# A change to a kernel

A Trainium2 kernel in raw Bass. Each change is traced through the code before it is run; then its result is given, and at the end why.

## The inputs

The reference program's inputs, by name, type and shape:

~~~text
L0_attn_x: float32 [2, 1024, 128]
L0_attn_Wq: float32 [128, 1024]
L0_attn_Wkv: float32 [128, 2048]
L0_attn_Wo: float32 [1024, 128]
L0_attn_bo: float32 [128]
L0_attn_rel_emb: float32 [32, 16]
L0_ffn_gate_w: float32 [8, 128]
L0_ffn_w1: float32 [8, 128, 256]
L0_ffn_w2: float32 [8, 256, 128]
L0_ffn_w3: float32 [8, 128, 256]
L1_attn_ln_gamma: float32 [128]
L1_attn_ln_beta: float32 [128]
L1_attn_light_qkv_w: float32 [128, 1536]
L1_attn_light_out_w: float32 [512, 128]
L1_attn_q_route_tok: float32 [128]
L1_attn_kv_route_tok: float32 [128]
L1_attn_heavy_gamma: float32 [128]
L1_attn_heavy_q_w: float32 [128, 512]
L1_attn_heavy_kv_w: float32 [8, 128, 128]
L1_attn_heavy_null_kv: float32 [2, 8, 64]
L1_attn_heavy_out_w: float32 [512, 128]
L1_attn_null_q_token: float32 [128]
L1_ffn_w_gate: float32 [352, 128]
L1_ffn_w_up: float32 [352, 128]
L1_ffn_w_down: float32 [128, 352]
~~~

## The kernel

This version passes the check below. Parts that the changes do not touch are left out, as marked.

~~~python
import math
from contextlib import ExitStack
import concourse.bass as bass
from concourse import mybir
FP32 = mybir.dt.float32
FP16 = mybir.dt.float16
I32 = mybir.dt.int32
ALU = mybir.AluOpType
ACT = mybir.ActivationFunctionType
AX = mybir.AxisListType
ds = bass.ds
P = 128
BATCH, SEQ, DIM = 2, 1024, 128
TOKENS = BATCH * SEQ
TILES = TOKENS // P
TPB = SEQ // P
BANK = 512
LN_EPS = 1e-5
DH = 64
L0_HEADS, L0_PAIRS = 16, 8
BUCKETS = 32
TABLE_W = (2 * TPB - 1) * P
EXPERTS, HIDDEN = 8, 256
L1_HEADS, L1_PAIRS = 8, 4
WINDOW = 64
MASKED = -1e30
SLOTS = 128
ROPE = DH // 2
class Shared:
    pass
def toeplitz_rows(vec, head):
    row = vec[ds(head, 1), 0:TABLE_W]
    return bass.AP(row.tensor, row.offset, [[1, P], [1, TABLE_W]])
# ... lines 34 to 82 stand in the diff
        std = held.enter_context(nc.sbuf_tensor(f"{name}_std", [P, TILES], FP32))
# ... lines 84 to 124 stand in the diff
                    else:
# ... lines 126 to 137 stand in the diff
    KB = SEQ // P
    UNITS = L0_PAIRS * BATCH
    PER_STEP = 4
    LOOK, RING = 3, 4
    PROJ = 6
    STACK_DMAS = [(h, row, n, src) for h in range(2)
                  for row, n, src in ((0, 0, 0), (1, 0, 1), (0, 1, 2), (1, 1, 2), (0, 2, 3), (1, 2, 3))]
    STACKED = 16 * len(STACK_DMAS)
    sem = nc.alloc_semaphore
    weights_in, tables_in = [sem(f"w_in{i}") for i in range(2)], [sem(f"table_in{i}") for i in range(2)]
# ... lines 148 to 154 left out
    with ExitStack() as held:
        W = held.enter_context(nc.sbuf_tensor("w_qkv", [P, 2, 3, P], FP32))
        table = held.enter_context(nc.sbuf_tensor("bias_table", [P, 2, 2, TABLE_W], FP32))
        parts = held.enter_context(nc.sbuf_tensor("qk_parts", [P, 4, SEQ], FP16))
        stacked = held.enter_context(nc.sbuf_tensor("qk_stacked", [P, 2, 2, 3, SEQ], FP16))
        vT = held.enter_context(nc.sbuf_tensor("vT", [P, BANK], FP32))
        v = held.enter_context(nc.sbuf_tensor("v", [P, 2, KB, P], FP32))
        probs = held.enter_context(nc.sbuf_tensor("probs", [P, RING, SEQ], FP32))
        neg_max = held.enter_context(nc.sbuf_tensor("neg_max", [P, RING], FP32))
        sums = held.enter_context(nc.sbuf_tensor("row_sums", [P, RING], FP32))
        inv = held.enter_context(nc.sbuf_tensor("row_inv", [P, RING], FP32))
        probsT = held.enter_context(nc.sbuf_tensor("probsT", [P, 2, 2, KB, GQ], FP32))
        scores = held.enter_context(nc.psum_tensor("scores", [P, 2, SEQ], FP32))
        turned = held.enter_context(nc.psum_tensor("turned", [P, SEQ], FP32))
        out_ps = held.enter_context(nc.psum_tensor("out_ps", [P, BANK], FP32))
        proj = held.enter_context(nc.psum_tensor("proj", [P, BANK], FP32))
        block = held.enter_context(nc.Block())
# ... lines 172 to 175 left out
        def _(sp):
            def load(pair, parity):
                for n, src in enumerate((Wq[:, ds(pair * P, P)], Wkv[:, ds(pair * P, P)],
                                         Wkv[:, ds(L0_HEADS * DH + pair * P, P)])):
                    sp.dma_start(W[:, parity, n, :], src).then_inc(weights_in[parity], 16)
                for h in range(2):
                    sp.dma_start(table[:, parity, h, :],
                                 toeplitz_rows(S.bias_vec, 2 * pair + h)).then_inc(tables_in[parity], 16)
            def stack(u, b):
                sp.wait_ge(proj_copied, PROJ * u + 4)
                for h, row, n, src in STACK_DMAS:
                    sp.dma_start(stacked[row * DH:(row + 1) * DH, b, h, n, :],
                                 parts[h * DH:(h + 1) * DH, src, :]).then_inc(parts_stacked, 16)
# ... lines 189 to 192 left out
            with sp.Fori(1, L0_PAIRS // 2) as it:
                for parity in range(2):
                    pair = 2 * it + parity
                    stack(BATCH * (pair - 1), 0)
                    sp.wait_ge(biased, (pair - 1) * BATCH * ROWS)
# ... lines 198 to 300 left out
        def _(dve):
            def bias_max(u, parity, r):
# ... lines 303 to 311 left out
                dve.tensor_tensor_reduce(probs[:, r % RING, :], scores[:, r % 2, :], table[:, parity, h, left:left + SEQ],
                                         -1.0, 3e38, ALU.add, ALU.min, neg_max[:, r % RING:r % RING + 1]).then_inc(biased, 1)
            def copy_projection(u, b, n):
# ... lines 315 to 319 left out
                if which < 2:
                    scale = DH ** -0.5 if which == 0 else 1.0
                    dve.tensor_scalar(parts[:, 2 * which, cols], proj[:, :], scale, None, ALU.mult).then_inc(high_ready, 1)
# ... lines 323 to 332 left out
            def invert_sum(u, r):
                R = ROWS * u + r
                dve.wait_ge(exp_done, R + 1)
                dve.reciprocal(inv[:, r % RING:r % RING + 1], sums[:, r % RING:r % RING + 1]).then_inc(sums_inverted, 1)
# ... lines 337 to 389 left out
        def _(pool):
            def scale(u, r):
                pool.wait_ge(sums_inverted, ROWS * u + r + 1)
                pool.tensor_tensor(probs[:, r % RING, :], probs[:, r % RING, :],
                                   inv[:, r % RING:r % RING + 1].broadcast_to([P, SEQ]), ALU.mult).then_inc(probs_scaled, 1)
            for r in range(ROWS):
                scale(0, r)
            with pool.Fori(1, UNITS) as u:
                for r in range(ROWS):
                    scale(u, r)
        @block.scalar
        def _(act):
            def exponent(u, r):
# ... lines 403 to 406 left out
                act.activation(probs[:, r % RING, :], probs[:, r % RING, :], ACT.Exp, bias=neg_max[:, r % RING:r % RING + 1],
                               scale=-1.0, accum_out=sums[:, r % RING:r % RING + 1]).then_inc(exp_done, 1)
            def copy_turned(u, r):
# ... lines 410 to 414 left out
                act.activation(probsT[:, g % 2, h, :, (qt % 2) * P:(qt % 2 + 1) * P],
                               turned[:, :].rearrange("p (a b) -> p a b", b=P), ACT.Copy).then_inc(turned_copied, 1)
# ... lines 417 to 420 left out
                        exponent(u, r + LOOK - 1)
                    elif not last_unit:
                        exponent(u + 1, r + LOOK - 1 - ROWS)
            for r in range(LOOK - 1):
                exponent(0, r)
            unit(0, False)
# ... lines 427 to 462 stand in the diff
    STEPS = EXPERTS * CHUNKS
    sem = nc.alloc_semaphore
    gate_in, logits_ready, logits_copied = sem("gate_in"), sem("logits_ready"), sem("logits_copied")
    chain, shifted, exped, weights_ready = sem("router_chain"), sem("router_shifted"), sem("router_exp"), sem("router_done")
    w_in = [sem(f"expert_in{i}") for i in range(2)]
    hidden_ready, silu_done, gated = sem("hidden_ready"), sem("silu_done"), sem("hidden_gated")
    y_ready, added = sem("expert_out_ready"), sem("expert_added")
    with ExitStack() as held:
        gateT = held.enter_context(nc.sbuf_tensor("gateT", [P, EXPERTS], FP32))
        logits = held.enter_context(nc.sbuf_tensor("logits", [P, TILES, EXPERTS], FP32))
        top = held.enter_context(nc.sbuf_tensor("route_max", [P, TILES], FP32))
# ... lines 474 to 476 left out
        inv = held.enter_context(nc.sbuf_tensor("route_inv", [P, TILES], FP32))
# ... lines 478 to 482 left out
        w2s = held.enter_context(nc.sbuf_tensor("w2s", [P, 2, HALVES, DIM], FP32))
        silu = held.enter_context(nc.sbuf_tensor("silu", [P, HALVES, BANK], FP32))
        hidden = held.enter_context(nc.sbuf_tensor("hidden", [P, 2, HALVES, BANK], FP32))
        logits_ps = held.enter_context(nc.psum_tensor("logits_ps", [P, BANK], FP32))
        hidden_ps = held.enter_context(nc.psum_tensor("hidden_ps", [P, HALVES, 2, BANK], FP32))
        y_ps = held.enter_context(nc.psum_tensor("y_ps", [P, 2, BANK], FP32))
        block = held.enter_context(nc.Block())
        @block.sync
        def _(sp):
            def load(e, parity):
                for n, w in enumerate((w1, w3)):
                    sp.dma_start(w13[:, parity, n, :], w[ds(e, 1), :, :].rearrange("e p n -> p (e n)")).then_inc(w_in[parity], 16)
                sp.dma_start(w2s[:, parity, :, :],
                             w2[ds(e, 1), :, :].rearrange("e (a p) n -> p (e a) n", p=P)).then_inc(w_in[parity], 16)
            sp.dma_start(gateT[:, :], gate_w.rearrange("e d -> d e"), allow_slow_non_contiguous=True).then_inc(gate_in, 16)
            load(0, 0)
            load(1, 1)
            with sp.Fori(0, EXPERTS // 2 - 1) as it:
                for parity in range(2):
                    sp.wait_ge(y_ready, CHUNKS * (2 * it + parity + 1))
                    load(2 * it + 2 + parity, parity)
        @block.tensor
        def _(pe):
# ... lines 506 to 510 left out
            def up(k, j, half):
                parity, c = (j // CHUNKS) % 2, j % CHUNKS
                if c == 0 and half == 0:
                    pe.wait_ge(w_in[parity], 48 * (k // (2 * CHUNKS) + 1))
# ... lines 515 to 520 left out
            def down(k, j):
                parity = (j // CHUNKS) % 2
                pe.wait_ge(gated, HALVES * k + HALVES)
                if not (isinstance(k, int) and k < 2):
                    pe.wait_ge(added, k - 1)
# ... lines 526 to 542 left out
        def _(act):
            act.wait_ge(shifted, 1)
            act.activation(expd[:, :, :], shift[:, :, :], ACT.Exp).then_inc(exped, 1)
            def step(k, half):
                act.wait_ge(hidden_ready, HALVES * k + half + 1)
                if not (isinstance(k, int) and k == 0):
                    act.wait_ge(gated, HALVES * (k - 1) + half + 1)
                act.activation(silu[:, half, :], hidden_ps[:, half, 0, :], ACT.Silu).then_inc(silu_done, 1)
            def steps(k0):
                for j in range(PER_LOOP):
                    for half in range(HALVES):
                        step(k0 + j, half)
            steps(0)
            with act.Fori(1, EXPERTS // 2) as it:
                steps(PER_LOOP * it)
        @block.vector
        def _(dve):
# ... lines 560 to 567 left out
            dve.tensor_tensor(shift[:, :, :], logits[:, :, :], top[:, :, None].broadcast_to([P, TILES, EXPERTS]),
                              ALU.subtract).then_inc(shifted, 1)
# ... lines 570 to 589 left out
            def add(k, j, e):
# ... lines 591 to 609 left out
def window_attention(nc, S, qkv_w):
# ... lines 611 to 614 left out
    KW, PADDED = P + 2 * PAD, SEQ + 2 * PAD
    VB = PADDED // P
    UNITS = L1_PAIRS * BATCH
    LOOK, RING = 3, 4
    PROJ, V_PARTS = 6, 3
    sem = nc.alloc_semaphore
    w_in, projected, proj_copied = sem("lw_in"), sem("l_projected"), sem("l_proj_copied")
# ... lines 622 to 624 left out
    inverted, scaled = sem("l_sums_inverted"), sem("l_probs_scaled")
# ... lines 626 to 629 left out
    with ExitStack() as held:
# ... lines 631 to 640 left out
        sums = held.enter_context(nc.sbuf_tensor("l_sums", [P, RING, 2], FP32))
        inv = held.enter_context(nc.sbuf_tensor("l_inv", [P, RING, 2], FP32))
        probsT = held.enter_context(nc.sbuf_tensor("l_probsT", [P, 2, 2, 2, P], FP32))
        scores = held.enter_context(nc.psum_tensor("l_scores", [P, 2, BANK], FP32))
        turned = held.enter_context(nc.psum_tensor("l_turned_ps", [P, BANK], FP32))
# ... lines 646 to 648 left out
        block = held.enter_context(nc.Block())
# ... lines 650 to 656 left out
        def _(sp):
            def load(pair):
                for n in range(3):
                    sp.dma_start(W[:, n, :], qkv_w[:, ds(n * L1_HEADS * DH + pair * P, P)]).then_inc(w_in, 16)
            load(0)
            sp.wait_ge(projected, BATCH * PROJ)
            load(1)
            sp.wait_ge(R.scored, 1)
            sp.dma_start(S.score_dram.rearrange("r (j c) -> (r j) c", c=R.SUB), R.e[:, :]).then_inc(R.hops, 16)
            sp.wait_ge(R.hops, R.SCORE_OUT)
            sp.dma_start(R.score4[:, :], S.score_dram).then_inc(R.hops, 16)
            sp.dma_start(R.left[:, 0, :], S.score_dram).then_inc(R.hops, 16)
            with sp.Fori(2, L1_PAIRS) as pair:
                sp.wait_ge(projected, BATCH * PROJ * pair)
                load(pair)
        @block.gpsimd
        def _(pool):
# ... lines 674 to 680 left out
            pool.affine_select(out=masks[:, :, :], in_=masks[:, :, :], compare_op=ALU.is_ge, fill=MASKED, base=0,
                               pattern=[[0, 3], [1, KW]], channel_multiplier=-1).then_inc(mask_link, 1)
            pool.wait_ge(mask_link, 1)
            pool.affine_select(out=masks[:, :, :], in_=masks[:, :, :], compare_op=ALU.is_ge, fill=MASKED,
                               base=2 * WINDOW, pattern=[[0, 3], [-1, KW]], channel_multiplier=1).then_inc(mask_link, 1)
# ... lines 686 to 688 left out
            def scale(u, r):
                step = ROWS * u + r
                pool.wait_ge(inverted, step + 1)
                if not zero_or(step - RING + 1):
                    pool.wait_ge(turned_ready, step - RING + 1)
                pool.tensor_tensor(probs_n[:, r % RING, :, :], probs[:, r % RING, :, :],
                                   inv[:, r % RING, :, None].broadcast_to([P, 2, KW]), ALU.mult).then_inc(scaled, 1)
# ... lines 696 to 797 left out
        def _(dve):
# ... lines 799 to 835 left out
            def descend(n):
# ... lines 837 to 840 left out
                if n + 2 < len(R.temps):
                    dve.tensor_scalar(R.relu[:, :], R.s[:, :], R.a[:, :], 0.0, ALU.add, ALU.max)
                    link(dve.scalar_tensor_tensor(R.m[:, :], R.a[:, :], -1.0, R.smax[:, :], ALU.mult, ALU.min))
                    dve.scalar_tensor_tensor(R.w[:, :], R.s[:, :], R.m[:, :], R.relu[:, :], ALU.subtract,
                                             ALU.subtract).then_inc(R.shifted, 1)
                else:
                    dve.tensor_scalar(R.w[:, :], R.s[:, :], R.a[:, :], 0.0, ALU.add, ALU.min).then_inc(R.shifted, 1)
# ... lines 848 to 887 left out
        def _(act):
            def exponent(u, r):
                step = ROWS * u + r
                act.wait_ge(masked, step + 1)
                if not zero_or(step - RING + 1):
                    act.wait_ge(scaled, step - RING + 1)
                    act.wait_ge(inverted, step - RING + 1)
# ... lines 895 to 922 left out
            def exponentials(n):
                act.wait_ge(R.shifted, n + 1)
                if n + 1 < len(R.temps):
                    act.activation(R.e[:, :], R.w[:, :], ACT.Exp, scale=1.0 / R.temps[n], accum_out=R.part[:, :]).then_inc(R.expd, 1)
                else:
                    act.activation(R.e[:, :], R.w[:, :], ACT.Exp, scale=1.0 / R.temps[n]).then_inc(R.scored, 1)
# ... lines 929 to 951 left out
            exponent(0, 1)
            for b in range(BATCH):
                unit(b, b, False, DESCENT[b])
            exponentials(len(R.temps) - 1)
            with act.Fori(1, L1_PAIRS - 1) as pair:
                for b in range(BATCH):
# ... lines 958 to 997 stand in the diff
    LOGK = math.log(SLOTS * 9.0 / 8.0)
    S_OUT, S_IN, SCORE_OUT, SCORE_IN, RANK_OUT, RANK_IN = 16, 48, 64, 96, 112, 144
    def __init__(self, nc, held):
        cur, self.temps = 4.0, []
        for _ in range(20):
            self.temps.append(max(cur, 0.03))
            cur = max(cur * 0.7, 0.03)
        self.temps.append(cur)
        sem = nc.alloc_semaphore
# ... lines 1007 to 1010 left out
        def tensor(name, *shape):
            return held.enter_context(nc.sbuf_tensor(name, list(shape), FP32))
        self.s4, self.s = tensor("s4", self.ROWS, SEQ), tensor("s128", P, self.SUB)
# ... lines 1014 to 1018 left out
        self.score4, self.left = tensor("score4", self.ROWS, SEQ), tensor("left4", self.ROWS, 2, SEQ)
        self.best8 = tensor("best8", self.ROWS, 8)
def add_scaled_log(dve, link, work, dst, value, factor, base):
# ... lines 1022 to 1024 left out
    dve.tensor_scalar(above, m, math.sqrt(2.0), None, ALU.add)
    link(dve.tensor_scalar(below, m, math.sqrt(2.0), 2.0 * factor, ALU.subtract, ALU.mult))
    link(dve.reciprocal(m, above))
    dve.tensor_scalar(k.bitcast(I32), bits, 23, None, ALU.logical_shift_right)
    link(dve.tensor_tensor(v, below, m, ALU.mult))
    dve.tensor_scalar(k, k.bitcast(I32), -126.5, factor * math.log(2.0), ALU.add, ALU.mult)
    link(dve.tensor_tensor(v2, v, v, ALU.mult))
    unit = (2.0 * factor) ** 2
    dve.tensor_tensor(k, k, base, ALU.add)
    link(dve.tensor_scalar(series, v2, 1.0 / (9.0 * unit ** 4), 1.0 / (7.0 * unit ** 3), ALU.mult, ALU.add))
# ... lines 1035 to 1041 stand in the diff
        self.tok_in, self.s_ready, self.s_copied = sem("tok_in"), sem("s_ready"), sem("s_copied")
        self.blocks_ready, self.blocks_copied = sem("blocks_ready"), sem("blocks_copied")
        self.own_link, self.gb_in = sem("own_link"), sem("ln_gb_in")
        self.toks = held.enter_context(nc.sbuf_tensor("toks", [P, 2], FP32))
        self.s_rows = held.enter_context(nc.sbuf_tensor("s_rows", [2, TOKENS], FP32))
        self.s_ps = held.enter_context(nc.psum_tensor("s_ps", [2, 3, BANK], FP32))
        self.blocks_ps = held.enter_context(nc.psum_tensor("blocks_ps", [P, BANK], FP32))
    def sync(self, sp):
        R, S, a = self.S.route, self.S, self.a
        for n, name in enumerate(("L1_attn_q_route_tok", "L1_attn_kv_route_tok")):
            sp.dma_start(self.toks[:, n:n + 1], a[name].rearrange("(p o) -> p o", o=1)).then_inc(self.tok_in, 16)
        for n, name in enumerate(("L1_attn_ln_gamma", "L1_attn_ln_beta")):
            sp.dma_start(self.gb[:, n:n + 1], a[name].rearrange("(p o) -> p o", o=1)).then_inc(self.gb_in, 16)
        sp.wait_ge(self.s_copied, 4)
        sp.dma_start(S.s_dram, self.s_rows[:, :]).then_inc(R.hops, 16)
        sp.wait_ge(R.hops, R.S_OUT)
        sp.dma_start(R.s[:, :], S.s_dram.rearrange("r (j c) -> (r j) c", c=R.SUB)).then_inc(R.hops, 16)
        sp.dma_start(R.s4[:, :], S.s_dram.rearrange("r (b n) -> (r b) n", b=BATCH)).then_inc(R.hops, 16)
    def gpsimd(self, pool):
        R = self.S.route
        pool.memset(R.own4[:, :], 1.0).then_inc(self.own_link, 1)
        pool.wait_ge(self.own_link, 1)
        pool.affine_select(out=R.own4[:, :], in_=R.own4[:, :], compare_op=ALU.is_ge, fill=0.0, base=0,
                           pattern=[[1, P]], channel_multiplier=-R.SUB).then_inc(self.own_link, 1)
        pool.wait_ge(self.own_link, 2)
        pool.affine_select(out=R.own4[:, :], in_=R.own4[:, :], compare_op=ALU.is_ge, fill=0.0, base=R.SUB - 1,
                           pattern=[[-1, P]], channel_multiplier=R.SUB).then_inc(R.own_ready, 1)
    def tensor(self, pe):
        R, S = self.S.route, self.S
        pe.wait_ge(self.tok_in, 32)
        for c in range(4):
            if c == 3:
                pe.wait_ge(self.s_copied, 1)
            pe.matmul(self.s_ps[:, c % 3, :], self.toks[:, :], S.XT[:, c * BANK:(c + 1) * BANK],
                      start=True, stop=True).then_inc(self.s_ready, 1)
        pe.wait_ge(R.own_ready, 1)
        pe.matmul(self.blocks_ps[:, 0:P], R.own4[:, :], R.own4[:, :], start=True, stop=True).then_inc(self.blocks_ready, 1)
    def vector(self, dve):
        R = self.S.route
        for c in range(4):
            dve.wait_ge(self.s_ready, c + 1)
            dve.tensor_copy(self.s_rows[:, c * BANK:(c + 1) * BANK], self.s_ps[:, c % 3, :]).then_inc(self.s_copied, 1)
        dve.wait_ge(self.blocks_ready, 1)
        dve.tensor_copy(R.same_row[:, :], self.blocks_ps[:, 0:P]).then_inc(self.blocks_copied, 1)
    def scalar(self, act):
        act.wait_ge(self.gb_in, 32)
def route_slots(nc, S, a):
    R = S.route
    ROWS = R.ROWS
    sem = nc.alloc_semaphore
    hops, chain, iota_ready, ranked = R.hops, sem("slots_chain"), sem("iota_ready"), sem("ranked")
    columns_ready, places_in = sem("columns_ready"), sem("places_in")
    wo_in, light_ready, light_added = sem("lwo_in"), sem("light_out_ready"), sem("light_added")
    last_left = R.left[:, R.ROUNDS % 2, :]
    with ExitStack() as held:
# ... lines 1097 to 1105 left out
        wo = held.enter_context(nc.sbuf_tensor("lwo", [P, L1_PAIRS, DIM], FP32))
        light_ps = held.enter_context(nc.psum_tensor("light_ps", [P, TILES // 4, BANK], FP32))
        col_ps = held.enter_context(nc.psum_tensor("col_ps", [P, TPB, 2, ROWS], FP32))
        block = held.enter_context(nc.Block())
        @block.sync
        def _(sp):
            sp.dma_start(wo[:, :, :], a["L1_attn_light_out_w"].rearrange("(a p) n -> p a n", p=P)).then_inc(wo_in, 16)
            for b in range(BATCH):
                sp.dma_start(S.src[:, b * TPB:(b + 1) * TPB, DIM:DIM + 2 * ROPE],
                             a["rope_table"].rearrange("(i p) n -> p i n", p=P)).then_inc(places_in, 16)
            sp.wait_ge(ranked, 1)
            sp.dma_start(S.rank_dram, slot4[:, :]).then_inc(hops, 16)
            sp.wait_ge(hops, R.RANK_OUT)
            for b in range(BATCH):
                sp.dma_start(slot_rows[:, b, :], S.rank_dram[b, :].partition_broadcast(P)).then_inc(hops, 16)
            sp.wait_ge(places_in, 32)
        @block.gpsimd
        def _(pool):
            pool.memset(ones4[:, :], 1.0).then_inc(iota_ready, 1)
            pool.iota(number[:, :], pattern=[[1, SLOTS]], base=1, channel_multiplier=0,
                      allow_small_or_imprecise_dtypes=True).then_inc(iota_ready, 1)
            pool.iota(slot_of_p[:, :], pattern=[[1, 1]], base=1, channel_multiplier=1,
                      allow_small_or_imprecise_dtypes=True).then_inc(iota_ready, 1)
        @block.tensor
        def _(pe):
# ... lines 1131 to 1136 left out
            pe.wait_ge(wo_in, 16)
# ... lines 1138 to 1146 left out
        def _(dve):
# ... lines 1148 to 1157 left out
            dve.tensor_tensor(slot4[:, :], place[:, :], chosen[:, :], ALU.mult).then_inc(ranked, 1)
# ... lines 1159 to 1167 left out
            def add_light(g):
                dve.wait_ge(light_ready, g + 1)
                rows = S.X[:, 4 * g:4 * g + 4, :].rearrange("p a b -> p (a b)")
# ... lines 1171 to 1178 left out
def routed_attention(nc, S, a):
# ... lines 1180 to 1183 left out
    sem = nc.alloc_semaphore
    w_in, picked, picked_copied = sem("h_in"), sem("h_picked"), sem("h_picked_copied")
    kvw_turned, kvw_copied, chain, nv_ready = sem("kvw_turned"), sem("kvw_copied"), sem("h_chain"), sem("null_v_ready")
    squared, rooted, normed, xs_turned, xs_copied = sem("h_squared"), sem("h_rooted"), sem("h_normed"), sem("h_xs_turned"), sem("h_xs_copied")
# ... lines 1188 to 1192 left out
    with ExitStack() as held:
# ... lines 1194 to 1196 left out
        wo = held.enter_context(nc.sbuf_tensor("h_wo", [P, L1_PAIRS, DIM], FP32))
        gamma = held.enter_context(nc.sbuf_tensor("h_gamma", [P, 1], FP32))
# ... lines 1199 to 1215 left out
        top = held.enter_context(nc.sbuf_tensor("h_top", [P, L1_HEADS], FP32))
# ... lines 1217 to 1219 left out
        inv = held.enter_context(nc.sbuf_tensor("h_inv", [P, L1_HEADS], FP32))
# ... lines 1221 to 1225 left out
        ps = held.enter_context(nc.psum_tensor("h_ps", [P, 8, BANK], FP32))
        block = held.enter_context(nc.Block())
# ... lines 1228 to 1245 left out
        def _(pool):
            pool.wait_ge(w_in, 176)
            pool.affine_select(out=null_v_diag[:, :, :], in_=null_v[:, None, :].broadcast_to([L1_HEADS, L1_HEADS, DH]),
                               compare_op=ALU.is_equal, fill=0.0, base=0, pattern=[[-1, L1_HEADS], [0, DH]],
                               channel_multiplier=1).then_inc(nv_ready, 1)
        @block.tensor
        def _(pe):
# ... lines 1253 to 1287 left out
            def scores(b):
# ... lines 1289 to 1292 left out
                for n, h in enumerate(ORDER):
                    rows = slice((h % 2) * DH, (h % 2 + 1) * DH)
# ... lines 1295 to 1336 left out
        def _(act):
# ... lines 1338 to 1344 left out
            act.activation(xsT[:, :, :].rearrange("p a b -> p (a b)"), ps[:, 6, :], ACT.Copy,
                           scale=gamma[:, 0:1]).then_inc(xs_copied, 1)
# ... lines 1347 to 1455 left out
def fp4_scale_and_round(dve, link, first_wait, work, src):
    top, inv, y, expo, scale, magic, rounded = work
    shape = [src.shape[0], src.shape[1], 16]
    link(dve.tensor_reduce(top, src, AX.X, ALU.max, apply_absolute_value=True))
# ... lines 1460 to 1467 left out
def fp4_ffn(nc, S, w_gate, w_up, w_down, out):
# ... lines 1469 to 1473 left out
    GT = 2
    GROUPS, GC = TILES // GT, GT * P
    HALF = TILES // 2 * DIM
    X0, GATE_UP, DOWN, X1, JOBS = range(5)
    LINKS = 7
    sem = nc.alloc_semaphore
    w_in, chain, rounded_ready, unshifted, rounded_done = sem("f_in"), sem("f_chain"), sem("f_rounded"), sem("f_unshifted"), sem("f_job_done")
    w_turned, w_copied, x_turned, x_copied = sem("f_w_turned"), sem("f_w_copied"), sem("f_x_turned"), sem("f_x_copied")
    picked, up_ready, silu_done, gated = sem("f_x_picked"), sem("f_up"), sem("f_silu"), sem("f_gated")
    h_turned, h_copied, y_ready, added, stored = sem("f_h_turned"), sem("f_h_copied"), sem("f_y"), sem("f_added"), sem("stored")
    with ExitStack() as held:
# ... lines 1485 to 1492 left out
        scale = held.enter_context(nc.sbuf_tensor("f_scale", [P, 2, HALF // 16], FP32))
        magic = held.enter_context(nc.sbuf_tensor("f_magic", [P, 2, HALF], FP32))
        rounded = held.enter_context(nc.sbuf_tensor("f_rounded_y", [P, 2, HALF], FP32))
# ... lines 1496 to 1503 left out
        h_ps = held.enter_context(nc.psum_tensor("f_h_ps", [P, GT, BANK], FP32))
        y_ps = held.enter_context(nc.psum_tensor("f_y_ps", [P, 2, BANK], FP32))
        block = held.enter_context(nc.Block())
# ... lines 1507 to 1518 left out
        def _(sp):
            for n, w in enumerate((w_gate, w_up)):
                sp.dma_start(wraw[:, n, :, :], w.rearrange("(m p) d -> p m d", p=WROWS)).then_inc(w_in, 16)
            sp.dma_start(wdraw[:, :], w_down).then_inc(w_in, 16)
            for part in range(4):
                n = TILES // 4
                sp.wait_ge(added, n // GT * (part + 1))
                b, lo = part // 2, part % 2 * n * P
                sp.dma_start(out[b, lo:lo + n * P, :].rearrange("(i p) d -> p i d", p=P),
                             S.X[:, part * n:(part + 1) * n, :]).then_inc(stored, 16)
            sp.wait_ge(stored, 64)
# ... lines 1530 to 1592 left out
        def _(act):
# ... lines 1594 to 1609 left out
            for m, (lo, rows) in enumerate(HB):
                act.activation(wdT[0:rows, m, :], up_ps[0:rows, 0, 1, m * P:(m + 1) * P], ACT.Copy).then_inc(w_copied, 1)
# ... lines 1612 to 1641 left out
        def _(pool):
            def finish(j, rows, cols, ring, dst):
                top, inv, y, expo, scales, shift, value = work(rows, cols, ring)
                pool.wait_ge(rounded_ready, j + 1)
                pool.tensor_tensor(value, value, shift, ALU.subtract).then_inc(unshifted, 1)
                pool.wait_ge(unshifted, j + 1)
                pool.tensor_tensor(blocks(dst), value, scales[:, :, None].broadcast_to([rows, cols // 16, 16]),
                                   ALU.mult).then_inc(rounded_done, 1)
# ... lines 1650 to 1661 left out
        def _(dve):
            def begin(j, rows, cols, ring, src):
# ... lines 1664 to 1671 left out
                fp4_scale_and_round(dve, link, first_wait, work(rows, cols, ring), blocks(src)).then_inc(rounded_ready, 1)
                assert step[0] == LINKS
            def group(g, ring):
                dve.wait_ge(silu_done, g + 1)
                dve.tensor_tensor(h[:, :, :], silu[:, :, :], up_ps[:, 1, :, 0:INNER], ALU.mult).then_inc(gated, 1)
                dve.wait_ge(gated, g + 1)
                begin(g + JOBS, P, GT * INNER, ring, h[:, :, :].rearrange("p a b -> p (a b)"))
            def add(g, ring):
                dve.wait_ge(y_ready, g + 1)
                rows = S.X[:, ds(g * GT, GT), :].rearrange("p t n -> p (t n)")
                dve.tensor_tensor(rows, rows, y_ps[:, ring, 0:GC], ALU.add).then_inc(added, 1)
            for j, (src, dst) in BEFORE.items():
                if j == GATE_UP:
                    dve.wait_ge(w_in, 48)
                begin(j, src.shape[0], src.shape[1], j % 2, src)
            for g in range(2):
                group(g, g)
            with dve.Fori(1, GROUPS // 2) as it:
                for ring in range(2):
                    group(2 * it + ring, ring)
                    add(2 * it + ring - 2, ring)
            for g in range(GROUPS - 2, GROUPS):
                add(g, g % 2)
GATHER_W = DIM + 2 * ROPE + 2
# ... lines 1696 to 1706 stand in the diff
          nc.sbuf_tensor("gathered_from", [P, TILES, GATHER_W], FP32) as S.src,
          nc.sbuf_tensor("slotT", [P, BATCH, SEQ], FP32) as S.slotT,
          nc.sbuf_tensor("heavy", [P, BATCH, DIM], FP32) as S.heavy,
          nc.sbuf_tensor("unchosen", [4, SEQ], FP32) as S.unchosen,
          ExitStack() as held):
        S.XN = S.src[:, :, 0:DIM]
        normalize(nc, S, "ln2", S.XT)
        S.route = Route(nc, held)
        with nc.sbuf_tensor("XLT", [P, TOKENS], FP32) as S.XLT:
            with (nc.sbuf_tensor("XL", [P, TILES, DIM], FP32) as XL,
                  nc.sbuf_tensor("ln_gb", [P, 2], FP32) as gb):
                normalize(nc, S, "ln_light", S.XLT, gamma=gb[:, 0:1], beta=gb[:, 1:2], src=S.XN, dst=XL,
                          beside=lambda stack: RouteScores(nc, S, a, gb, stack))
            window_attention(nc, S, a["L1_attn_light_qkv_w"])
# ... lines 1721 to 1730 stand in the diff
    S.XT = nc.alloc_sbuf_tensor("XT", [P, TOKENS], FP32)
    S.ident = nc.alloc_sbuf_tensor("ident", [P, P], FP32)
    S.s_dram = nc.dram_tensor("s_dram", [2, TOKENS], FP32, kind="Internal").ap()
    S.score_dram = nc.dram_tensor("score_dram", [4, SEQ], FP32, kind="Internal").ap()
    S.rank_dram = nc.dram_tensor("rank_dram", [4, SEQ], FP32, kind="Internal").ap()
    S.bias_vec = nc.dram_tensor("bias_vec", [L0_HEADS, 2 * SEQ], FP32, kind="Internal").ap()
# ... lines 1737 to 1743 stand in the diff
    firsts = [0, 1, 2, 3, 4, 5, 6, 7, 8, 12, 16, 23, 32, 46, 64, 91]
    rel = SEQ - 1 - np.arange(2 * SEQ)
    bucket = np.searchsorted(np.array(firsts), np.abs(rel), side="right") - 1 + (rel > 0) * (BUCKETS // 2)
    return (bucket[None, :] == np.arange(BUCKETS)[:, None]).astype(np.float32)
def rope_table(np):
    inv_freq = (1.0 / 10000.0 ** (np.arange(0, DH, 2, dtype=np.float32) / DH)).astype(np.float32)
    angle = np.arange(SEQ, dtype=np.float32)[:, None] * inv_freq[None]
    return np.concatenate([np.cos(angle), np.sin(angle)], axis=1).astype(np.float32)
def host_arrays(np):
    return {"bucket_onehot": bucket_rows(np), "rope_table": rope_table(np)}
def kernel(**inputs):
# ... lines 1755 to 1761 left out
    out = nc.dram_tensor("out", [BATCH, SEQ, DIM], FP32, kind="ExternalOutput").ap()
    program(nc, args, out)
    return run_bass_kernel_spmd(nc, [arrays], core_ids=[0]).results[0]["out"]
~~~

## The check

Each version is built for the chip and then run in the instruction-level simulator with its race detector on. The run must end, and the outputs must be finite and agree with the reference within bounds. A version can fail by a data race, a semaphore race, a deadlock, NaN or inf, wrong values, a read of memory that it has not written, or a refusal by the build. The simulator fills memory that was never written with NaN and refuses most reads of bytes that still belong to an earlier tile.

## Change 1, to the kernel above

~~~diff
--- before.py
+++ after.py
@@ -34,49 +34,64 @@
 def backwards(tensor, last, n):
     ap = tensor[:, last:last + 1]
     return bass.AP(ap.tensor, ap.offset, [ap.ap[0], [-1, n]])
-def constants(nc, S, x, rel_emb, bucket_onehot):
-    got_x, got_emb = nc.alloc_semaphore("x_loaded"), nc.alloc_semaphore("emb_loaded")
-    ident_ready, vec_ready = nc.alloc_semaphore("ident_ready"), nc.alloc_semaphore("bias_row_ready")
-    vec_copied, vec_stored = nc.alloc_semaphore("bias_row_copied"), nc.alloc_semaphore("bias_row_stored")
-    with ExitStack() as held:
-        emb = held.enter_context(nc.sbuf_tensor("emb", [BUCKETS, L0_HEADS], FP32))
-        onehot = held.enter_context(nc.sbuf_tensor("onehot", [BUCKETS, 2 * SEQ], FP32))
-        bias_row = held.enter_context(nc.sbuf_tensor("bias_row", [L0_HEADS, 2 * SEQ], FP32))
-        bias_ps = held.enter_context(nc.psum_tensor("bias_row_ps", [L0_HEADS, 4, BANK], FP32))
-        block = held.enter_context(nc.Block())
-        @block.sync
-        def _(sp):
-            sp.dma_start(onehot[:, :], bucket_onehot).then_inc(got_emb, 16)
-            sp.dma_start(emb[:, :], rel_emb).then_inc(got_emb, 16)
-            sp.dma_start(S.X[:, :, :], x.rearrange("b (i p) d -> p (b i) d", p=P)).then_inc(got_x, 16)
-            sp.wait_ge(vec_copied, 4)
-            sp.dma_start(S.bias_vec, bias_row[:, :]).then_inc(vec_stored, 16)
-            sp.wait_ge(vec_stored, 16)
-            sp.wait_ge(got_x, 16)
-        @block.gpsimd
-        def _(pool):
-            pool.memset(S.ident[:, :], 0.0).then_inc(ident_ready, 1)
-            pool.wait_ge(ident_ready, 1)
-            pool.affine_select(out=S.ident[:, :], in_=S.ident[:, :], compare_op=ALU.not_equal, fill=1.0,
-                               base=0, pattern=[[-1, P]], channel_multiplier=1).then_inc(ident_ready, 1)
-        @block.tensor
-        def _(pe):
-            pe.wait_ge(got_emb, 32)
-            for c in range(4):
-                pe.matmul(bias_ps[:, c, :], emb[:, :], onehot[:, c * BANK:(c + 1) * BANK],
-                          start=True, stop=True).then_inc(vec_ready, 1)
-        @block.vector
-        def _(dve):
-            for c in range(4):
-                dve.wait_ge(vec_ready, c + 1)
-                dve.tensor_copy(bias_row[:, c * BANK:(c + 1) * BANK], bias_ps[:, c, :]).then_inc(vec_copied, 1)
+class Beside:
+    def sync(self, sp):
+        pass
+    def gpsimd(self, pool):
+        pass
+    def tensor(self, pe):
+        pass
+    def scalar(self, act):
+        pass
+    def before_group(self, dve, g):
+        pass
+    def vector(self, dve):
+        pass
+class Constants(Beside):
+    def __init__(self, nc, S, held, x, rel_emb, bucket_onehot):
+        self.S, self.x, self.rel_emb, self.bucket_onehot = S, x, rel_emb, bucket_onehot
+        sem = nc.alloc_semaphore
+        self.got_x, self.got_emb, self.ident_zeroed, self.ident_ready = sem("x_loaded"), sem("emb_loaded"), sem("ident_zeroed"), sem("ident_ready")
+        self.vec_ready, self.vec_copied, self.vec_stored = sem("bias_row_ready"), sem("bias_row_copied"), sem("bias_row_stored")
+        self.emb = held.enter_context(nc.sbuf_tensor("emb", [BUCKETS, L0_HEADS], FP32))
+        self.onehot = held.enter_context(nc.sbuf_tensor("onehot", [BUCKETS, 2 * SEQ], FP32))
+        self.bias_row = held.enter_context(nc.sbuf_tensor("bias_row", [L0_HEADS, 2 * SEQ], FP32))
+        self.bias_ps = held.enter_context(nc.psum_tensor("bias_row_ps", [L0_HEADS, 4, BANK], FP32))
+    def sync(self, sp):
+        for b in range(BATCH):
+            sp.dma_start(self.S.X[:, b * TPB:(b + 1) * TPB, :],
+                         self.x[b, :, :].rearrange("(i p) d -> p i d", p=P)).then_inc(self.got_x, 16)
+        sp.dma_start(self.onehot[:, :], self.bucket_onehot).then_inc(self.got_emb, 16)
+        sp.dma_start(self.emb[:, :], self.rel_emb).then_inc(self.got_emb, 16)
+        sp.wait_ge(self.vec_copied, 4)
+        sp.dma_start(self.S.bias_vec, self.bias_row[:, :]).then_inc(self.vec_stored, 16)
+        sp.wait_ge(self.vec_stored, 16)
+    def gpsimd(self, pool):
+        ident = self.S.ident
+        pool.memset(ident[:, :], 0.0).then_inc(self.ident_zeroed, 1)
+        pool.wait_ge(self.ident_zeroed, 1)
+        pool.affine_select(out=ident[:, :], in_=ident[:, :], compare_op=ALU.not_equal, fill=1.0,
+                           base=0, pattern=[[-1, P]], channel_multiplier=1).then_inc(self.ident_ready, 1)
+    def tensor(self, pe):
+        pe.wait_ge(self.got_emb, 32)
+        for c in range(4):
+            pe.matmul(self.bias_ps[:, c, :], self.emb[:, :], self.onehot[:, c * BANK:(c + 1) * BANK],
+                      start=True, stop=True).then_inc(self.vec_ready, 1)
+        pe.wait_ge(self.ident_ready, 1)
+    def before_group(self, dve, g):
+        dve.wait_ge(self.got_x, 32 if g >= 2 else 16)
+    def vector(self, dve):
+        for c in range(4):
+            dve.wait_ge(self.vec_ready, c + 1)
+            dve.tensor_copy(self.bias_row[:, c * BANK:(c + 1) * BANK], self.bias_ps[:, c, :]).then_inc(self.vec_copied, 1)
 def normalize(nc, S, name, out_T=None, gamma=None, beta=None, src=None, dst=None, beside=None):
     src = S.X if src is None else src
     dst = S.XN if dst is None else dst
     stats_done, aggregated, eps_added, rooted, inverted, normed, turned, copied = S.norm_sems
     calls, turned_calls = S.norm_calls
     S.norm_calls = (calls + 1, turned_calls + (out_T is not None))
-    groups = TILES // 4
+    PER = 4
+    groups = TILES // PER
     with ExitStack() as held:
         st = held.enter_context(nc.sbuf_tensor(f"{name}_st", [P, TILES, 6], FP32))
         mv = held.enter_context(nc.sbuf_tensor(f"{name}_mv", [P, TILES, 2], FP32))
@@ -84,41 +99,50 @@
         var = held.enter_context(nc.sbuf_tensor(f"{name}_var", [P, TILES], FP32))
         rstd = held.enter_context(nc.sbuf_tensor(f"{name}_rstd", [P, TILES], FP32))
         ps = held.enter_context(nc.psum_tensor(f"{name}_ps", [P, 4, BANK], FP32))
-        other = beside(held) if beside is not None else None
+        other = beside(held) if beside is not None else Beside()
         block = held.enter_context(nc.Block())
-        if other is not None:
-            @block.sync
-            def _(sp):
-                other.sync(sp)
-            @block.gpsimd
-            def _(pool):
-                other.gpsimd(pool)
+        @block.sync
+        def _(sp):
+            other.sync(sp)
+        @block.gpsimd
+        def _(pool):
+            other.gpsimd(pool)
         @block.vector
         def _(dve):
-            for i in range(TILES):
-                dve.bn_stats(st[:, i, :], src[:, i, :]).then_inc(stats_done, 1)
-            for i in range(TILES):
-                dve.wait_ge(stats_done, TILES * calls + i + 1)
-                dve.bn_aggr(mv[:, i, :], st[:, i, :]).then_inc(aggregated, 1)
-            dve.wait_ge(aggregated, TILES * (calls + 1))
-            dve.tensor_scalar(var[:, :], mv[:, :, 1], LN_EPS, None, ALU.add).then_inc(eps_added, 1)
-            if other is not None:
-                other.vector(dve)
-            dve.wait_ge(rooted, calls + 1)
-            dve.reciprocal(rstd[:, :], std[:, :]).then_inc(inverted, 1)
-            dve.wait_ge(inverted, calls + 1)
-            for i in range(TILES):
-                dve.tensor_scalar(dst[:, i, :], src[:, i, :], mv[:, i, 0:1], rstd[:, i:i + 1],
-                                  ALU.subtract, ALU.mult).then_inc(normed, 1)
+            def statistics(g):
+                other.before_group(dve, g)
+                for i in range(PER * g, PER * g + PER):
+                    dve.bn_stats(st[:, i, :], src[:, i, :]).then_inc(stats_done, 1)
+                for i in range(PER * g, PER * g + PER):
+                    dve.wait_ge(stats_done, TILES * calls + i + 1)
+                    dve.bn_aggr(mv[:, i, :], st[:, i, :]).then_inc(aggregated, 1)
+                dve.wait_ge(aggregated, TILES * calls + PER * g + PER)
+                tiles = slice(PER * g, PER * g + PER)
+                dve.tensor_scalar(var[:, tiles], mv[:, tiles, 1], LN_EPS, None, ALU.add).then_inc(eps_added, 1)
+            def scale(g):
+                tiles = slice(PER * g, PER * g + PER)
+                dve.wait_ge(rooted, groups * calls + g + 1)
+                dve.reciprocal(rstd[:, tiles], std[:, tiles]).then_inc(inverted, 1)
+                dve.wait_ge(inverted, groups * calls + g + 1)
+                for i in range(PER * g, PER * g + PER):
+                    dve.tensor_scalar(dst[:, i, :], src[:, i, :], mv[:, i, 0:1], rstd[:, i:i + 1],
+                                      ALU.subtract, ALU.mult).then_inc(normed, 1)
+            statistics(0)
+            for g in range(1, groups):
+                statistics(g)
+                scale(g - 1)
+            other.vector(dve)
+            scale(groups - 1)
         @block.scalar
         def _(act):
-            act.wait_ge(eps_added, calls + 1)
-            act.activation(std[:, :], var[:, :], ACT.Sqrt).then_inc(rooted, 1)
-            if other is not None:
-                other.scalar(act)
+            for g in range(groups):
+                tiles = slice(PER * g, PER * g + PER)
+                act.wait_ge(eps_added, groups * calls + g + 1)
+                act.activation(std[:, tiles], var[:, tiles], ACT.Sqrt).then_inc(rooted, 1)
+            other.scalar(act)
             if out_T is not None:
                 for g in range(groups):
-                    act.wait_ge(turned, TILES * turned_calls + 4 * (g + 1))
+                    act.wait_ge(turned, TILES * turned_calls + PER * (g + 1))
                     cols = out_T[:, g * BANK:(g + 1) * BANK]
                     if gamma is None:
                         act.activation(cols, ps[:, g, :], ACT.Copy).then_inc(copied, 1)
@@ -126,12 +150,11 @@
                         act.activation(cols, ps[:, g, :], ACT.Identity, bias=beta, scale=gamma).then_inc(copied, 1)
         @block.tensor
         def _(pe):
-            if other is not None:
-                other.tensor(pe)
+            other.tensor(pe)
             if out_T is not None:
                 for i in range(TILES):
                     pe.wait_ge(normed, TILES * calls + i + 1)
-                    pe.transpose(ps[:, i // 4, (i % 4) * P:(i % 4 + 1) * P], dst[:, i, :],
+                    pe.transpose(ps[:, i // PER, (i % PER) * P:(i % PER + 1) * P], dst[:, i, :],
                                  S.ident[:, :]).then_inc(turned, 1)
 def bias_attention(nc, S, Wq, Wkv):
     ROWS, GROUPS, GQ = 16, 4, 2 * P
@@ -427,36 +450,35 @@
             with act.Fori(1, UNITS - 1) as u:
                 unit(u, False)
             unit(UNITS - 1, True)
-def project_out(nc, S, Wo, bo):
-    sem = nc.alloc_semaphore
-    wo_in, out_ready, added, bo_added = sem("wo_in"), sem("l0_out_ready"), sem("l0_added"), sem("bo_added")
-    with ExitStack() as held:
-        wo = held.enter_context(nc.sbuf_tensor("wo", [P, L0_PAIRS, DIM], FP32))
-        bo_rows = held.enter_context(nc.sbuf_tensor("bo_rows", [P, DIM], FP32))
-        ps = held.enter_context(nc.psum_tensor("l0_out", [P, 4, BANK], FP32))
-        block = held.enter_context(nc.Block())
-        @block.sync
-        def _(sp):
-            sp.dma_start(wo[:, :, :], Wo.rearrange("(a p) n -> p a n", p=P)).then_inc(wo_in, 16)
-            sp.dma_start(bo_rows[:, :], bo.partition_broadcast(P)).then_inc(wo_in, 16)
-        @block.tensor
-        def _(pe):
-            pe.wait_ge(wo_in, 32)
-            for i in range(TILES):
-                for pair in range(L0_PAIRS):
-                    last = pe.matmul(ps[:, i // 4, (i % 4) * P:(i % 4 + 1) * P], S.OT[:, pair, i * P:(i + 1) * P],
-                                     wo[:, pair, :], start=pair == 0, stop=pair == L0_PAIRS - 1)
-                last.then_inc(out_ready, 1)
-        @block.vector
-        def _(dve):
-            dve.wait_ge(wo_in, 32)
-            dve.tensor_tensor(S.X[:, :, :], S.X[:, :, :], bo_rows[:, None, :].broadcast_to([P, TILES, DIM]),
-                              ALU.add).then_inc(bo_added, 1)
-            dve.wait_ge(bo_added, 1)
-            for g in range(TILES // 4):
-                dve.wait_ge(out_ready, 4 * g + 4)
-                rows = S.X[:, 4 * g:4 * g + 4, :].rearrange("p a b -> p (a b)")
-                dve.tensor_tensor(rows, rows, ps[:, g, :], ALU.add).then_inc(added, 1)
+class ProjectOut(Beside):
+    def __init__(self, nc, S, held, Wo, bo):
+        self.S, self.Wo, self.bo = S, Wo, bo
+        sem = nc.alloc_semaphore
+        self.wo_in, self.out_ready, self.added, self.bo_added = sem("wo_in"), sem("l0_out_ready"), sem("l0_added"), sem("bo_added")
+        self.wo = held.enter_context(nc.sbuf_tensor("wo", [P, L0_PAIRS, DIM], FP32))
+        self.bo_rows = held.enter_context(nc.sbuf_tensor("bo_rows", [P, DIM], FP32))
+        self.ps = held.enter_context(nc.psum_tensor("l0_out", [P, 4, BANK], FP32))
+    def sync(self, sp):
+        sp.dma_start(self.wo[:, :, :], self.Wo.rearrange("(a p) n -> p a n", p=P)).then_inc(self.wo_in, 16)
+        sp.dma_start(self.bo_rows[:, :], self.bo.partition_broadcast(P)).then_inc(self.wo_in, 16)
+    def tensor(self, pe):
+        pe.wait_ge(self.wo_in, 32)
+        for i in range(TILES):
+            for pair in range(L0_PAIRS):
+                last = pe.matmul(self.ps[:, i // 4, (i % 4) * P:(i % 4 + 1) * P], self.S.OT[:, pair, i * P:(i + 1) * P],
+                                 self.wo[:, pair, :], start=pair == 0, stop=pair == L0_PAIRS - 1)
+            last.then_inc(self.out_ready, 1)
+    def before_group(self, dve, g):
+        X = self.S.X
+        if g == 0:
+            dve.wait_ge(self.wo_in, 32)
+            dve.tensor_tensor(X[:, :, :], X[:, :, :], self.bo_rows[:, None, :].broadcast_to([P, TILES, DIM]),
+                              ALU.add).then_inc(self.bo_added, 1)
+            dve.wait_ge(self.bo_added, 1)
+        dve.wait_ge(self.out_ready, 4 * g + 4)
+        rows = X[:, 4 * g:4 * g + 4, :].rearrange("p a b -> p (a b)")
+        dve.tensor_tensor(rows, rows, self.ps[:, g, :], ALU.add).then_inc(self.added, 1)
+        dve.wait_ge(self.added, g + 1)
 def experts(nc, S, gate_w, w1, w2, w3):
     CHUNKS, HALVES = TOKENS // BANK, HIDDEN // P
     PER_LOOP = 2 * CHUNKS
@@ -958,40 +980,35 @@
                     unit(2 * pair + b, b, False)
             for b in range(BATCH):
                 unit(UNITS - 2 + b, b, b == 1)
-def combine(nc, S, null_tok):
-    sem = nc.alloc_semaphore
-    w_in, out_ready, added = sem("c_in"), sem("c_out_ready"), sem("c_added")
-    null_ready = sem("null_rows_ready")
-    with ExitStack() as held:
-        null_row = held.enter_context(nc.sbuf_tensor("null_row", [4, DIM], FP32))
-        null_rows = held.enter_context(nc.sbuf_tensor("null_rows", [4, BATCH, DIM], FP32))
-        ps = held.enter_context(nc.psum_tensor("c_ps", [P, 4, BANK], FP32))
-        block = held.enter_context(nc.Block())
-        @block.sync
-        def _(sp):
-            sp.dma_start(null_row[:, :], null_tok.partition_broadcast(4)).then_inc(w_in, 16)
-        @block.gpsimd
-        def _(pool):
-            pool.wait_ge(w_in, 16)
-            pool.affine_select(out=null_rows[:, :, :], in_=null_row[:, None, :].broadcast_to([4, BATCH, DIM]),
-                               compare_op=ALU.is_equal, fill=0.0, base=0, pattern=[[-1, BATCH], [0, DIM]],
-                               channel_multiplier=1).then_inc(null_ready, 1)
-        @block.tensor
-        def _(pe):
-            pe.wait_ge(w_in, 16)
-            pe.wait_ge(null_ready, 1)
-            for i in range(TILES):
-                b, t = i // TPB, i % TPB
-                dst = ps[:, i // 4, (i % 4) * P:(i % 4 + 1) * P]
-                pe.matmul(dst, S.slotT[:, b, t * P:(t + 1) * P], S.heavy[:, b, :], start=True, stop=False)
-                pe.matmul(dst, S.unchosen[:, t * P:(t + 1) * P], null_rows[:, b, :], start=False,
-                          stop=True).then_inc(out_ready, 1)
-        @block.vector
-        def _(dve):
-            for g in range(TILES // 4):
-                dve.wait_ge(out_ready, 4 * g + 4)
-                rows = S.X[:, 4 * g:4 * g + 4, :].rearrange("p a b -> p (a b)")
-                dve.tensor_tensor(rows, rows, ps[:, g, :], ALU.add).then_inc(added, 1)
+class Combine(Beside):
+    def __init__(self, nc, S, held, null_tok):
+        self.S, self.null_tok = S, null_tok
+        sem = nc.alloc_semaphore
+        self.null_in, self.null_ready, self.out_ready, self.added = sem("null_in"), sem("null_rows_ready"), sem("c_out_ready"), sem("c_added")
+        self.null_row = held.enter_context(nc.sbuf_tensor("null_row", [4, DIM], FP32))
+        self.null_rows = held.enter_context(nc.sbuf_tensor("null_rows", [4, BATCH, DIM], FP32))
+        self.ps = held.enter_context(nc.psum_tensor("c_ps", [P, 4, BANK], FP32))
+    def sync(self, sp):
+        sp.dma_start(self.null_row[:, :], self.null_tok.partition_broadcast(4)).then_inc(self.null_in, 16)
+    def gpsimd(self, pool):
+        pool.wait_ge(self.null_in, 16)
+        pool.affine_select(out=self.null_rows[:, :, :], in_=self.null_row[:, None, :].broadcast_to([4, BATCH, DIM]),
+                           compare_op=ALU.is_equal, fill=0.0, base=0, pattern=[[-1, BATCH], [0, DIM]],
+                           channel_multiplier=1).then_inc(self.null_ready, 1)
+    def tensor(self, pe):
+        S = self.S
+        pe.wait_ge(self.null_ready, 1)
+        for i in range(TILES):
+            b, t = i // TPB, i % TPB
+            dst = self.ps[:, i // 4, (i % 4) * P:(i % 4 + 1) * P]
+            pe.matmul(dst, S.slotT[:, b, t * P:(t + 1) * P], S.heavy[:, b, :], start=True, stop=False)
+            pe.matmul(dst, S.unchosen[:, t * P:(t + 1) * P], self.null_rows[:, b, :], start=False,
+                      stop=True).then_inc(self.out_ready, 1)
+    def before_group(self, dve, g):
+        dve.wait_ge(self.out_ready, 4 * g + 4)
+        rows = self.S.X[:, 4 * g:4 * g + 4, :].rearrange("p a b -> p (a b)")
+        dve.tensor_tensor(rows, rows, self.ps[:, g, :], ALU.add).then_inc(self.added, 1)
+        dve.wait_ge(self.added, g + 1)
 class Route:
     ROWS, SUB = 4, 32
     ROUNDS = SLOTS // 8
@@ -1035,7 +1052,7 @@
     for n in (5, 3, 1):
         link(dve.tensor_scalar(series, series, v2, 1.0 / (n * unit ** ((n - 1) // 2)), ALU.mult, ALU.add))
     link(dve.scalar_tensor_tensor(dst, series, v, k, ALU.mult, ALU.add))
-class RouteScores:
+class RouteScores(Beside):
     def __init__(self, nc, S, a, gb, held):
         self.S, self.a, self.gb = S, a, gb
         sem = nc.alloc_semaphore
@@ -1696,11 +1713,12 @@
 def layer0(nc, S, a):
     with nc.sbuf_tensor("OT", [P, L0_PAIRS, TOKENS], FP32) as S.OT:
         with nc.sbuf_tensor("XN0", [P, TILES, DIM], FP32) as S.XN:
-            normalize(nc, S, "ln0", S.XT)
+            normalize(nc, S, "ln0", S.XT, beside=lambda stack: Constants(
+                nc, S, stack, a["L0_attn_x"], a["L0_attn_rel_emb"], a["bucket_onehot"]))
         bias_attention(nc, S, a["L0_attn_Wq"], a["L0_attn_Wkv"])
-        project_out(nc, S, a["L0_attn_Wo"], a["L0_attn_bo"])
-    with nc.sbuf_tensor("XN1", [P, TILES, DIM], FP32) as S.XN:
-        normalize(nc, S, "ln1", S.XT)
+        with nc.sbuf_tensor("XN1", [P, TILES, DIM], FP32) as S.XN:
+            normalize(nc, S, "ln1", S.XT, beside=lambda stack: ProjectOut(
+                nc, S, stack, a["L0_attn_Wo"], a["L0_attn_bo"]))
     experts(nc, S, a["L0_ffn_gate_w"], a["L0_ffn_w1"], a["L0_ffn_w2"], a["L0_ffn_w3"])
 def layer1(nc, S, a, out):
     with (nc.sbuf_tensor("OTL", [P, L1_PAIRS, TOKENS], FP32) as S.OTL,
@@ -1721,10 +1739,9 @@
         with nc.sbuf_tensor("picks", [P, 4, TPB, SLOTS], FP32) as S.picks:
             route_slots(nc, S, a)
             routed_attention(nc, S, a)
-        combine(nc, S, a["L1_attn_null_q_token"])
-    with nc.sbuf_tensor("XN3", [P, TILES, DIM], FP32) as S.XN:
-        normalize(nc, S, "ln3")
-        fp4_ffn(nc, S, a["L1_ffn_w_gate"], a["L1_ffn_w_up"], a["L1_ffn_w_down"], out)
+        S.XN = S.XT[:, :].rearrange("p (i d) -> p i d", d=DIM)
+        normalize(nc, S, "ln3", beside=lambda stack: Combine(nc, S, stack, a["L1_attn_null_q_token"]))
+    fp4_ffn(nc, S, a["L1_ffn_w_gate"], a["L1_ffn_w_up"], a["L1_ffn_w_down"], out)
 def program(nc, a, out):
     S = Shared()
     S.X = nc.alloc_sbuf_tensor("X", [P, TILES, DIM], FP32)
@@ -1737,7 +1754,6 @@
     S.norm_sems = [nc.alloc_semaphore(f"norm_{n}") for n in
                    ("stats", "aggregated", "eps_added", "rooted", "inverted", "normed", "turned", "copied")]
     S.norm_calls = (0, 0)
-    constants(nc, S, a["L0_attn_x"], a["L0_attn_rel_emb"], a["bucket_onehot"])
     layer0(nc, S, a)
     layer1(nc, S, a, out)
 def bucket_rows(np):
~~~

### Trace

1. Hunks in order.
   - `constants` becomes `Constants(Beside)`. The X load is split into two DMAs on `got_x`, the identity gets `ident_zeroed` and `ident_ready`, and `bias_row_ps` takes 4 banks.
   - `normalize` runs per group of 4 tiles. This touches `st`, `mv`, `var`, `std`, `rstd` and the `norm_sems` counts.
   - `normalize` always emits its sync and gpsimd bodies, and calls `before_group`.
   - `project_out` becomes `ProjectOut`, with `l0_out` in 4 banks, run beside ln1.
   - `combine` becomes `Combine`, with `c_ps` in 4 banks, run beside ln3.
   - `RouteScores` inherits `Beside`.
   - `layer0`: XN1 moves inside the scope of OT. `layer1`: XN becomes a view of XT.
   - `program` drops the call to `constants`.

2. The split load. For b=0 and b=1, SP issues `sp.dma_start(self.S.X[:, b * TPB:(b + 1) * TPB, :], ...).then_inc(self.got_x, 16)` with no wait between them. The consumer is `dve.wait_ge(self.got_x, 32 if g >= 2 else 16)`.
   - Group 0 reads tiles 0-3 and group 1 reads tiles 4-7. Both belong to batch 0 (TPB=8) and both wait for 16.
   - Groups 2 and 3 read tiles 8-15 and wait for 32, which is the full total.
   - Question: does 16 prove that the b=0 DMA has landed?

3. Each DMA has 128 partitions outermost on both sides, so k=16: sixteen engines each add 1. Both DMAs are in flight on the one semaphore. Suppose engine 15 is late with its share of b=0 while engine 0 has already finished its share of b=1. The counts are then 15 from b=0 plus 1 from b=1, and the sum is 16.
   - The Trainium skill's DMA page describes exactly this: with two DMAs in flight sharing a semaphore, a wait for the first one's total can pass before it has fully landed. It asks for one semaphore per in-flight slot.
   - Being issued on the same SP queue gives no cover, since completion is not FIFO per issuing engine.
   - So the wait for 16 can be met by increments of either DMA, and `bn_stats` on tiles 0-7 is not ordered behind the whole of the first DMA. This one stays open: it is a semaphore race.

4. Do the printed waits elsewhere do the same? `got_emb` waits 32 for two DMAs, `tok_in` 32 for two, `wo_in` 32 for two, and the fp4 `w_in` 48 for three. `hops` waits for S_OUT=16 before the next DMAs are issued. All of these wait for the whole of what is outstanding; only `got_x` at 16 waits for part of it.

5. Order of the other Constants work. PE waits `got_emb` at 32, then issues four matmuls into four banks, then waits `ident_ready` at 1 before its transposes.
   - Pool zeroes the identity, waits `ident_zeroed` at 1, and `affine_select` gives `ident_ready`. So S.ident is written before the first `pe.transpose`.
   - DVE copies bank c after `vec_ready` reaches c+1, and that bank is not written again. SP stores after `vec_copied` reaches 4 and waits `vec_stored` at 16 before the block ends. These close.

6. Counts in `normalize`. Call 0, g=0: `aggregated` waits for 4. At g=3 it waits for 16. At call 1, g=0, it waits for 16+4=20.
   - `eps_added`, `rooted` and `inverted` rise 4 per call. At call 1, g=0, the wait is 4·1+0+1=5; at g=3 it is 8.
   - `normed` rises 16 per call and PE waits 16·calls+i+1. `turned` waits 16·turned_calls+4(g+1). All agree with the increments.

7. Could the interleaving deadlock? DVE runs statistics(0), statistics(1), scale(0), statistics(2), scale(1), statistics(3), scale(2), `other.vector`, scale(3).
   - ACT computes all four square roots before `other.scalar` and needs only `eps_added`. scale(3) needs `rooted`, which by then has no dependence on later DVE work.
   - `RouteScores.tensor` waits `s_copied` at 1, which comes from `other.vector`; that in turn needs only `s_ready` and `blocks_ready` from PE work issued earlier. Its `scalar` waits `gb_in`, whose DMAs SP issues before its own wait.
   - For ln0, `vec_ready` depends on the embedding DMAs only. No cycle appears.

8. ProjectOut. PE issues 16 groups of 8 matmuls. `out_ready` at 4g+4 means that bank g has all four of its 128-column pieces, and later matmuls go to later banks. Thus DVE reads of bank g do not meet PE writes to it.
   - Before that, at g=0, the bo addition waits `wo_in` at 32 and then `bo_added` at 1.
   - Each group's addition is followed by `dve.wait_ge(self.added, g + 1)` before its `bn_stats`. scale(g-1) reads group g-1 only, while the addition writes group g. OT still stands, because XN1 moved inside its scope. Closed.

9. Combine. The removed PE wait on `w_in` loses nothing: `null_ready` follows Pool's wait on `null_in` at 16. DVE waits `out_ready` and `added` as in step 8. The class reads `slotT`, `heavy` and `unchosen`, still held at that point.
   - ln3 writes its normalised rows into the XT view `[P, 16, 128]`, which is 2048 floats and matches TOKENS. With `out_T` None, no transpose in this call writes XT. XT is a permanent allocation, so fp4_ffn may read the view after the `with` ends.
   - Whether fp4_ffn also uses XT as scratch stands in lines left out.

10. PSUM and operands. ln0, ln1 and ln3 each hold 4 banks of `ps` plus 4 of the guest, which is 8 of 8. SBUF in ln0 holds OT at 64 KiB and X, XT, XN0, onehot and bias_row at 8 KiB each, plus small tensors, far below about 208 KiB. The new column slices are ordinary DVE and ACT operands, and no Pool instruction touches PSUM. No refusal is seen here.

11. Weighing. The arithmetic, counts, banks and lifetimes close. What remains is the wait for 16 on `got_x` while two 16-count DMAs are outstanding. It is met in the first block, at the first `before_group(dve, 0)`, and it is structural: the program gives nothing that decides which increments satisfy it. The stale read of X would be its consequence, but the ambiguous wait itself is the nearer fault. The forecast is a semaphore race on `x_loaded`. Some doubt remains in case the detector takes DMAs of one queue as completing in order.

Verdict before the run: it fails with a semaphore race (chance of passing: 13 in 100).

### Result

The version failed with a semaphore race.

~~~text
SemaphoreRace: DVE (I-69) waits for semaphore $108 x_loaded >= 16, which can be met by SP (I-52) (incremented it to 16) and also by SP (I-53) (incremented it to 32): on hardware the wait may pass after either.
~~~

## Trying a fix

Step 3 found this fault. The message's DVE wait for x_loaded at 16 is the one in `before_group` at group 0; I-52 and I-53 are the two loads of `S.X`, whose increments share `got_x`. A repair can give each load its own semaphore, waited on in full.

~~~diff
--- before.py
+++ after.py
@@ -52,5 +52,6 @@
         self.S, self.x, self.rel_emb, self.bucket_onehot = S, x, rel_emb, bucket_onehot
         sem = nc.alloc_semaphore
-        self.got_x, self.got_emb, self.ident_zeroed, self.ident_ready = sem("x_loaded"), sem("emb_loaded"), sem("ident_zeroed"), sem("ident_ready")
+        self.got_x = [sem(f"x_loaded{b}") for b in range(BATCH)]
+        self.got_emb, self.ident_zeroed, self.ident_ready = sem("emb_loaded"), sem("ident_zeroed"), sem("ident_ready")
         self.vec_ready, self.vec_copied, self.vec_stored = sem("bias_row_ready"), sem("bias_row_copied"), sem("bias_row_stored")
         self.emb = held.enter_context(nc.sbuf_tensor("emb", [BUCKETS, L0_HEADS], FP32))
@@ -61,5 +62,5 @@
         for b in range(BATCH):
             sp.dma_start(self.S.X[:, b * TPB:(b + 1) * TPB, :],
-                         self.x[b, :, :].rearrange("(i p) d -> p i d", p=P)).then_inc(self.got_x, 16)
+                         self.x[b, :, :].rearrange("(i p) d -> p i d", p=P)).then_inc(self.got_x[b], 16)
         sp.dma_start(self.onehot[:, :], self.bucket_onehot).then_inc(self.got_emb, 16)
         sp.dma_start(self.emb[:, :], self.rel_emb).then_inc(self.got_emb, 16)
@@ -80,5 +81,5 @@
         pe.wait_ge(self.ident_ready, 1)
     def before_group(self, dve, g):
-        dve.wait_ge(self.got_x, 32 if g >= 2 else 16)
+        dve.wait_ge(self.got_x[g // 2], 16)
     def vector(self, dve):
         for c in range(4):
~~~

Groups 0 and 1 wait for the batch 0 load and groups 2 and 3 for the batch 1 load, each on a semaphore that only that load raises, so 16 is its full count. One more semaphore is allocated; the message numbers `x_loaded` 108, and the core has 256, so some risk remains there. A second fault in the regrouped `normalize` or in lines left out, hidden by this first stop, is the larger doubt. Chance of passing: 77 in 100.

The patched version passed the check.

The pass confirms the cause: with one semaphore per load, each wait for 16 asks for that load's full count, and no second fault shows in the simulator; the patched version was not run on a chip. It cures the fault. Groups 0 and 1 still start without the load of batch 1, so the overlap is kept and one more semaphore is the cost. No other printed wait needs the same repair.

## Why change 1 failed

A wait on a semaphore proves one DMA complete when it asks for that DMA's full count and no other increment in flight can supply the counts it asks for. The rule is in the message and, for the chip, on the Trainium skill's DMA page. Before the change one DMA loaded all of X, and SP waited for its full 16 before the block ended. A chip could read stale rows of X in `bn_stats`; this was not run.

The trace in hindsight. Steps 2 and 3 decided it.

Step 4 holds. It named S_OUT alone among the printed `hops` waits, but the later ones also ask for the whole: SCORE_OUT = 64 counts all four DMAs issued on `hops` up to it, and RANK_OUT = 112 counts all seven.

The doubt in step 11, that DMAs of one queue might count as ordered, is settled: the checker rejects the shared wait. Step 9 left the use of XT in `fp4_ffn` open on left-out lines; the patched version passed, so no fault showed there. Step 7 is loose where it says that the copies in `RouteScores.vector` need only PE work issued earlier: the fourth `s_ready` matmul and the `blocks_ready` matmul come after PE's wait for `s_copied` at 1. There is still no cycle, because the first copy needs only `s_ready` at 1.

To carry over. When one DMA is split into several on one semaphore so that consumers can start early, check whether any wait asks for less than the total in flight. If so, the DMAs that the wait does not count need another semaphore, or must be issued after that wait or after the counted DMAs are known to be complete.
